# A change to a kernel

A Trainium2 kernel in raw Bass. Each change is traced through the code before it is run; then its result is given, and at the end why.

## The inputs

From the reference program:

~~~python
kernel_name = 'mk_lm_tower_d4_tok_ids512_r4_46eee4'
~~~

The reference program's inputs, by name, type and shape:

~~~text
x: int32 [2, 1024]
L0_tok_feature_table: float32 [121, 37]
L0_tok_special_embed: float32 [4, 128]
L0_tok_W1: float32 [37, 64]
L0_tok_b1: float32 [64]
L0_tok_W2: float32 [64, 128]
L0_tok_b2: float32 [128]
L0_attn_Wq: float32 [128, 128]
L0_attn_bq: float32 [128]
L0_attn_Wk: float32 [128, 128]
L0_attn_bk: float32 [128]
L0_attn_Wv: float32 [128, 128]
L0_attn_bv: float32 [128]
L0_ffn_fc1_w: float32 [512, 128]
L0_ffn_fc1_b: float32 [512]
L0_ffn_fc2_w: float32 [64, 512]
L0_ffn_fc2_b: float32 [64]
L1_attn_w_attn: float32 [128, 1544]
L1_attn_w_proj: float32 [512, 128]
L1_ffn_ln_g: float32 [128]
L1_ffn_ln_b: float32 [128]
L1_ffn_w_r: float32 [8, 128]
L1_ffn_b_r: float32 [8]
L1_ffn_W1: float32 [8, 128, 512]
L1_ffn_b1: float32 [8, 512]
L1_ffn_W2: float32 [8, 512, 128]
L1_ffn_b2: float32 [8, 128]
L2_attn_w_qkv: float32 [384, 128]
L2_attn_w_proj: float32 [128, 128]
L2_attn_b_proj: float32 [128]
L2_ffn_pos_w: float32 [128, 1, 3]
L2_ffn_pos_b: float32 [128]
L2_ffn_qkv_w: float32 [384, 128]
L2_ffn_qkv_b: float32 [384]
L2_ffn_wo_w: float32 [128, 128]
L2_ffn_wo_b: float32 [128]
L3_attn_Lambda_re: float32 [64]
L3_attn_Lambda_im: float32 [64]
L3_attn_B: float32 [64, 128, 2]
L3_attn_C: float32 [128, 64, 2]
L3_attn_D: float32 [128]
L3_attn_log_step: float32 [64]
L3_ffn_gate_w: float32 [128, 16]
L3_ffn_gate_b: float32 [16]
L3_ffn_shared_w1: float32 [128, 192]
L3_ffn_shared_b1: float32 [192]
L3_ffn_shared_w2: float32 [96, 128]
L3_ffn_shared_b2: float32 [128]
L3_ffn_shared_act: float32 [5]
L3_ffn_expert_w1: float32 [16, 128, 192]
L3_ffn_expert_b1: float32 [16, 192]
L3_ffn_expert_w2: float32 [16, 96, 128]
L3_ffn_expert_b2: float32 [16, 128]
L3_ffn_expert_act: float32 [16, 5]
~~~

## The kernel

This version passes the check below. Parts that the changes do not touch are left out, as marked.

~~~python
from contextlib import ExitStack
import numpy as np
import concourse.bass as bass
from concourse import mybir
F32 = mybir.dt.float32
I32 = mybir.dt.int32
ACT = mybir.ActivationFunctionType
ALU = mybir.AluOpType
AX = mybir.AxisListType
P = 128
D = 128
B = 2
S = 1024
N = B * S
TILES = N // P
CH = S // P
BF16 = mybir.dt.bfloat16
VOC = 121
EPS = 1e-5
BANK = 512
BIG = 1.0e30
FROM = 1
def signals(nc, m, prefix):
    def sem(name):
        m.signals.append(nc.alloc_semaphore(prefix + name))
        return m.signals[-1]
    return sem
def recycle(nc, m, w):
    nc.clear_and_free_semaphores(m.signals)
    m.signals = []
    nc.all_engine_barrier()
class Core:
    pass
def row(ap1d):
    return ap1d.rearrange("(a d) -> a d", a=1)
def col(ap1d):
# ... lines 37 to 43 stand in the diff
    out["ident"] = np.eye(P, dtype=np.float32)
    half, pos = D // 2, np.linspace(0.0, 1.0, D, dtype=np.float32) * np.float32(D // 2 - 1)
    i0 = np.clip(np.floor(pos).astype(np.int32), 0, half - 2)
    w = pos - i0.astype(np.float32)
    up = np.zeros((D, half), np.float32)
# ... lines 49 to 54 left out
    div = np.float32(2.0 * np.pi) / np.power(np.float32(S), np.arange(0, RET_D, 2, dtype=np.float32) / np.float32(RET_D))
    ang = np.arange(S, dtype=np.float32)[:, None] * div[None, :].astype(np.float32)
    freq = (np.arange(P) % RET_D) // 2
    out["ropecos"] = np.cos(ang).T[freq].astype(np.float32)
# ... lines 59 to 68 stand in the diff
        small = ctx.enter_context(nc.sbuf_tensor(f"{name}_small", [P, 8, TILES], F32))
        ps = ctx.enter_context(nc.psum_tensor(f"{name}_ps", [P, 4, BANK], F32))
        sem = signals(nc, m, f"{name}_")
        chain, var_ready, rstd_ready, normed, turned = (sem(x) for x in ("chain", "var_ready", "rstd_ready", "normed", "turned"))
# ... lines 73 to 75 left out
        block = ctx.enter_context(nc.Block())
        @block.vector
        def _(dve):
# ... lines 79 to 93 left out
            for t in range(TILES):
                if t % HALF == 0:
                    dve.wait_ge(rstd_ready, t // HALF + 1)
                dve.tensor_scalar(dst[:, t, :], src[:, t, :], mean[:, t:t + 1], rstd[:, t:t + 1],
                                  ALU.subtract, ALU.mult).then_inc(normed, 1)
        @block.gpsimd
        def _(pool):
            for k, of in enumerate(halves):
                pool.wait_ge(var_ready, k + 1)
                pool.tensor_tensor(rstd[:, of], small[:, 4, of], m.neghalf[:, of], ALU.pow).then_inc(rstd_ready, 1)
# ... lines 104 to 106 left out
        def _(pe):
            for t in range(TILES):
                pe.wait_ge(normed, t + 1)
                ins = pe.transpose(ps[:, t // 4, (t % 4) * P:(t % 4 + 1) * P], dst[:, t, :], m.ident)
                if t % 4 == 3:
                    ins.then_inc(turned, 1)
        @block.scalar
        def _(act):
            for g in range(TILES // 4):
                act.wait_ge(turned, g + 1)
                out = dstT[:, g * BANK:(g + 1) * BANK]
                if gain is None:
                    act.activation(out, ps[:, g, :], ACT.Copy)
                else:
                    act.activation(out, ps[:, g, :], ACT.Identity, bias=shift, scale=gain)
def load_stage(nc, m, w):
    with ExitStack() as ctx:
        def raw(name, shape, dt=F32):
            return ctx.enter_context(nc.sbuf_tensor(f"raw_{name}", shape, dt))
        sem = signals(nc, m, "")
# ... lines 127 to 156 left out
        jobs = [(raw_qkv0[:, c, :], m.wqkv0[:, c, :]) for c in range(3)]
# ... lines 158 to 167 left out
        block = ctx.enter_context(nc.Block())
        @block.scalar
        def _(act):
            for i, (_, dst) in enumerate(jobs):
                act.wait_ge(turned, i + 1)
                r, c = dst.shape
                act.activation(dst, ps[0:r, i % 8, 0:c], ACT.Copy).then_inc(copied, 1)
# ... lines 175 to 184 left out
def stage_l0_tables(nc, m, w):
    with ExitStack() as ctx:
        def sb(name, shape, dt=F32):
            return ctx.enter_context(nc.sbuf_tensor(f"l0_{name}", shape, dt))
        sem = signals(nc, m, "l0_")
        featT, hid = sb("featT", [37, VOC]), sb("hid", [64, VOC])
        gelu, emb, emb_n = sb("gelu", [VOC, D]), sb("emb", [VOC, D]), sb("emb_n", [VOC, D])
# ... lines 192 to 207 left out
        pe_step, act_step, dve_step, pool_step, special = (sem(x) for x in ("pe", "act", "dve", "pool", "special"))
        v_ones = sem("v_ones")
        SC = float(D) ** -0.5
        block = ctx.enter_context(nc.Block())
# ... lines 212 to 263 left out
        def _(sp):
            sp.wait_ge(dve_step, 1)
            sp.dma_start(emb[0:1, :], w["L0_tok_special_embed"][0:1, :]).then_inc(special, 16)
            sp.dma_start(emb[107:110, :], w["L0_tok_special_embed"][1:4, :]).then_inc(special, 16)
# ... lines 268 to 285 left out
            def link(ins):
                steps[0] += 1
                ins.then_inc(dve_step, 1)
                dve.wait_ge(dve_step, steps[0])
# ... lines 290 to 329 left out
def stage_l0_ffn(nc, m, w):
    NP = N // 2
    with ExitStack() as ctx:
        def sb(name, shape, dt=F32):
            return ctx.enter_context(nc.sbuf_tensor(f"l0f_{name}", shape, dt))
        sem = signals(nc, m, "l0f_")
        sT, hid = sb("sT", [P, NP]), sb("hid", [P, 4, NP])
# ... lines 337 to 344 left out
        hid_ready, hid_done, out_ready, out_done, dup = (sem(x) for x in ("hid_ready", "hid_done", "out_ready", "out_done", "dup"))
        change_ready, change_done = sem("change_ready"), sem("change_done")
        block = ctx.enter_context(nc.Block())
# ... lines 348 to 409 left out
        def sb(name, shape, dt=F32):
            return ctx.enter_context(nc.sbuf_tensor(f"l1_{name}", shape, dt))
# ... lines 412 to 418 left out
        r.pick = sb("pick", [P, RET_H, P], BF16)
# ... lines 420 to 425 left out
        def sb(name, shape, dt=F32):
            return ctx.enter_context(nc.sbuf_tensor(f"l1g_{name}", shape, dt))
        sem = signals(nc, m, "l1g_")
        x, u, w1, lw = (sb(k, [P, TILES * RET_H]) for k in ("x", "u", "w1", "lw"))
        spread = sb("spread", [P, TILES, SPLIT])
        LT, rest = sb("LT", [SPLIT, N]), sb("rest", [SPLIT, N])
        rows = sb("rows", [P, RET_H])
# ... lines 433 to 436 left out
        gates_ready, dve_step, act_step, pe_step = sem("gates_ready"), sem("dve_step"), sem("act_step"), sem("pe_step")
        v_ready, v_done, v_ones = sem("v_ready"), sem("v_done"), sem("v_ones")
        swapped, split_step = sem("swapped"), sem("split_step")
        block = ctx.enter_context(nc.Block())
# ... lines 441 to 506 left out
            def link(ins):
                steps[0] += 1
                ins.then_inc(dve_step, 1)
                dve.wait_ge(dve_step, steps[0])
# ... lines 511 to 555 left out
def l1_heads(nc, m, r):
# ... lines 557 to 560 left out
    with ExitStack() as ctx:
        def sb(name, shape, dt=F32):
            return ctx.enter_context(nc.sbuf_tensor(f"l1h_{name}", shape, dt))
        sem = signals(nc, m, "l1h_")
# ... lines 565 to 585 left out
        block = ctx.enter_context(nc.Block())
# ... lines 587 to 692 left out
        def _(dve):
# ... lines 694 to 696 left out
            with dve.Fori(0, B) as b:
# ... lines 698 to 771 left out
                for g in range(CH // 2):
                    yjob = 4 * RET_H + g
                    dve.wait_ge(y_filled, FROM + b * YJOBS + yjob + 1)
                    hh = m.h[:, bass.ds(b * CH + 2 * g, 2), :]
# ... lines 776 to 831 left out
def router(nc, m, r, name, E, wrT, extra):
    G = E + extra
    with ExitStack() as ctx:
        def sb(x, shape, dt=F32):
            return ctx.enter_context(nc.sbuf_tensor(f"{name}_{x}", shape, dt))
        sem = signals(nc, m, f"{name}_")
        lg, left, pick, kept = (sb(x, [P, TILES, E]) for x in ("lg", "left", "pick", "kept"))
        mx = sb("mx", [P, 3, TILES])
        ps_l = ctx.enter_context(nc.psum_tensor(f"{name}_ps_l", [P, BANK], F32))
        logits, exps, dve_step = sem("logits"), sem("exps"), sem("dve_step")
        block = ctx.enter_context(nc.Block())
        @block.tensor
        def _(pe):
            pe.wait_ge(r.s_router, r.n_router)
            pe.matmul(ps_l[:, 0:TILES * E].rearrange("p (t e) -> p t e", e=E), m.one[0:1, :],
                      r.b_r[:, :].unsqueeze(1).broadcast_to([1, TILES, E]), start=True, stop=False)
            for t in range(TILES):
                ins = pe.matmul(ps_l[:, t * E:(t + 1) * E], r.hT[:, t * P:(t + 1) * P], wrT, start=False, stop=(t == TILES - 1))
            ins.then_inc(logits, 1)
        @block.scalar
        def _(act):
            act.wait_ge(dve_step, 7)
            act.activation(r.gates[:, :, 0:E], lg[:, :, :], ACT.Exp).then_inc(exps, 1)
        @block.vector
        def _(dve):
            steps = [0]
            def link(ins):
                steps[0] += 1
                ins.then_inc(dve_step, 1)
                dve.wait_ge(dve_step, steps[0])
            def wide(x):
                return x.unsqueeze(2).broadcast_to([P, TILES, E])
            def take(k):
# ... lines 865 to 868 left out
                link(dve.tensor_tensor(pick[:, :, :], pick[:, :, :], wide(mx[:, 2, :]), ALU.is_equal))
            order = m.order[:, 16 - E:16].unsqueeze(1).broadcast_to([P, TILES, E])
            dve.wait_ge(logits, 1)
            link(dve.tensor_copy(left[:, :, :].rearrange("p t e -> p (t e)"), ps_l[:, 0:TILES * E]))
# ... lines 873 to 880 stand in the diff
            link(dve.tensor_reduce(mx[:, 0, :], r.gates[:, :, 0:E], AX.X, ALU.add))
            link(dve.reciprocal(mx[:, 0, :], mx[:, 0, :]))
            link(dve.tensor_tensor(r.gates[:, :, 0:E], r.gates[:, :, 0:E], wide(mx[:, 0, :]), ALU.mult))
# ... lines 884 to 1003 stand in the diff
            return ctx.enter_context(nc.sbuf_tensor(f"l1f_{name}", shape, dt))
# ... lines 1005 to 1016 stand in the diff
                sp.wait_ge(r.s_router, 48)
# ... lines 1018 to 1023 stand in the diff
    GROUPS = TILES // 4
    with ExitStack() as ctx:
        def sb(name, shape, dt=F32):
            return ctx.enter_context(nc.sbuf_tensor(f"l2_{name}", shape, dt))
        sem = signals(nc, m, "l2_")
# ... lines 1029 to 1032 left out
            def _(sp):
                sp.dma_start(b_proj[:, :], row(w["L2_attn_b_proj"])).then_inc(bias_in, 16)
# ... lines 1035 to 1045 left out
        ps_t = ctx.enter_context(nc.psum_tensor("l2_ps_t", [P, BANK], F32))
        ps_y = ctx.enter_context(nc.psum_tensor("l2_ps_y", [P, 2, BANK], F32))
        qkv_ready, qkv_in, qk_ready, qk_used, av_ready, dve_step, exps, normed, av_done = (
            sem(x) for x in ("qkv_ready", "qkv_in", "qk_ready", "qk_used", "av_ready", "dve_step", "exps", "normed", "av_done"))
        o_ready, o_turned, oT_in, spread, y_in, regrouped, yT_in, out_ready, out_used = (
            sem(x) for x in ("o_ready", "o_turned", "oT_in", "spread", "y_in", "regrouped", "yT_in", "out_ready", "out_used"))
        block = ctx.enter_context(nc.Block())
# ... lines 1053 to 1202 left out
        def sb(name, shape, dt=F32):
            return ctx.enter_context(nc.sbuf_tensor(f"t_{name}", shape, dt))
# ... lines 1205 to 1214 left out
        def sb(name, shape, dt=F32):
            return ctx.enter_context(nc.sbuf_tensor(f"tp_{name}", shape, dt))
        sem = signals(nc, m, "tp_")
# ... lines 1218 to 1220 left out
        ps_b = ctx.enter_context(nc.psum_tensor("tp_ps_b", [P, BANK], F32))
        loaded, dve_step, pool_step, v_ready, v_done, b_ready = (
            sem(x) for x in ("loaded", "dve_step", "pool_step", "v_ready", "v_done", "b_ready"))
        block = ctx.enter_context(nc.Block())
        @block.sync
        def _(sp):
            sp.dma_start(posw[:, :], w["L2_ffn_pos_w"].rearrange("d a k -> d (a k)")).then_inc(loaded, 16)
            sp.dma_start(posb[:, :], col(w["L2_ffn_pos_b"]), allow_slow_non_contiguous=True).then_inc(loaded, 16)
            sp.dma_start(r.qkvb[:, :], row(w["L2_ffn_qkv_b"])).then_inc(loaded, 16)
            sp.dma_start(r.wo_b[:, :], row(w["L2_ffn_wo_b"])).then_inc(loaded, 16)
            sp.wait_ge(loaded, 64)
# ... lines 1232 to 1256 left out
        def _(act):
            for t in range(CH):
                act.wait_ge(v_ready, t + 1)
                act.activation(r.v[:, t, :, 0:TW], ps_v[:, t % 2, 0:D].rearrange("p (h d) -> p h d", h=TH), ACT.Copy).then_inc(v_done, 1)
# ... lines 1261 to 1263 left out
            def link(ins):
                steps[0] += 1
                ins.then_inc(dve_step, 1)
                dve.wait_ge(dve_step, steps[0])
# ... lines 1268 to 1277 left out
def topk_attend(nc, m, r):
    SC = float(D) ** -0.5
# ... lines 1280 to 1283 left out
        def sb(name, shape, dt=F32):
            return ctx.enter_context(nc.sbuf_tensor(f"ta_{name}", shape, dt))
        sem = signals(nc, m, "ta_")
# ... lines 1287 to 1297 left out
        ps_t = ctx.enter_context(nc.psum_tensor("ta_ps_t", [P, S], F32))
# ... lines 1299 to 1303 left out
        s_ready, s_free, first_out, left_ready, left_exp, kept, turned, exT_in = (
            sem(x) for x in ("s_ready", "s_free", "first_out", "left_ready", "left_exp", "kept", "turned", "exT_in"))
# ... lines 1306 to 1308 left out
        block = ctx.enter_context(nc.Block())
# ... lines 1310 to 1418 left out
            def turn(at, i):
                act.wait_ge(turned, at.item0 + (i + 1))
                act.activation(exT[:, i % 2, :, :].rearrange("p j q -> p (j q)"), ps_t[:, :], ACT.Copy).then_inc(exT_in, 1)
# ... lines 1422 to 1531 left out
    def sb(name, shape, dt=F32):
        return ctx.enter_context(nc.sbuf_tensor(f"l3_{name}", shape, dt))
    r = Core()
    r.w1, r.w2, r.v1, r.v2, r.dd = (sb(x, [P, P]) for x in ("w1", "w2", "v1", "v2", "dd"))
# ... lines 1536 to 1543 left out
        def sb(name, shape, dt=F32):
            return ctx.enter_context(nc.sbuf_tensor(f"l3p_{name}", shape, dt))
        small = sb("small", [P, 32])
        r.B, r.C, r.D = sb("B", [ST, D, 2]), sb("C", [P, ST, 2]), sb("D", [P, 1])
# ... lines 1548 to 1555 left out
        ps_b = ctx.enter_context(nc.psum_tensor("l3p_ps_b", [P, BANK], F32))
        ps_c = ctx.enter_context(nc.psum_tensor("l3p_ps_c", [P, BANK], F32))
        sem = signals(nc, m, "l3p_")
        dve_step, act_step, outs, turned, x_ready = (sem(k) for k in ("dve_step", "act_step", "outs", "turned", "x_ready"))
# ... lines 1560 to 1562 left out
        ROUND = 12582912.0
        PI_BELOW = 3.1415925
        block = ctx.enter_context(nc.Block())
# ... lines 1566 to 1616 left out
            def link(ins):
                steps[0] += 1
                ins.then_inc(dve_step, 1)
                dve.wait_ge(dve_step, steps[0])
# ... lines 1621 to 1662 left out
def ssm_run(nc, m, r):
    JOBS = N // BANK
    with ExitStack() as ctx:
        def sb(name, shape, dt=F32):
            return ctx.enter_context(nc.sbuf_tensor(f"l3r_{name}", shape, dt))
        sem = signals(nc, m, "l3r_")
# ... lines 1669 to 1673 left out
        bu_ready, bu_used, z_ready, y_ready, u_ready, v_ready, out_ready, out_used = (
            sem(k) for k in ("bu_ready", "bu_used", "z_ready", "y_ready", "u_ready", "v_ready", "out_ready", "out_used"))
        block = ctx.enter_context(nc.Block())
        @block.tensor
        def _(pe):
            def drive(j):
# ... lines 1680 to 1682 left out
                pe.matmul(ps_2[:, j % 2, :], r.w2[:, :], m.xnT[:, j * BANK:(j + 1) * BANK], start=True, stop=True).then_inc(bu_ready, 1)
# ... lines 1684 to 1698 left out
        def _(dve):
            def add(j):
                dve.wait_ge(out_ready, j + 1)
                hh = m.h[:, 4 * j:4 * j + 4, :]
                dve.tensor_tensor(hh, hh, ps_o[:, j % 2, :].rearrange("p (t d) -> p t d", t=4), ALU.add).then_inc(out_used, 1)
            for j in range(JOBS):
# ... lines 1705 to 1712 left out
                dve.tensor_tensor_scan(y[:, j, :], r.fade[:, 0:1].broadcast_to([P, BANK]), z[:, k, :], start, ALU.mult, ALU.add)\
                   .then_inc(y_ready, 1)
                dve.wait_ge(y_ready, j + 1)
# ... lines 1716 to 1722 left out
        def _(pool):
            for j in range(JOBS):
                k, c = j % 2, slice((j % 2) * BANK, (j % 2 + 1) * BANK)
                pool.wait_ge(y_ready, j + 1)
                if j >= 2:
                    pool.wait_ge(out_ready, j - 1)
                pool.tensor_tensor(v[:, k, :], y[:, j, :], r.sin[:, c], ALU.mult).then_inc(v_ready, 1)
L3_E, L3_I = 16, 96
def stage_l3_ffn(nc, m, w):
    G = L3_E + 1
    with ExitStack() as ctx:
# ... lines 1734 to 1740 stand in the diff
        r.clamp = sb("clamp", [P, G, 2])
        r.limit = sb("limit", [P, 2, 2, G])
        r.b2_dram, r.b2_shared = w["L3_ffn_expert_b2"], row(w["L3_ffn_shared_b2"])
        sem = signals(nc, m, "l3f_")
        r.s_router, r.n_router = sem("router"), 32
        r.s_par, r.n_par = sem("par"), 64
        with nc.Block() as block:
            @block.sync
            def _(sp):
                sp.dma_start(r.gate_w[:, :], w["L3_ffn_gate_w"]).then_inc(r.s_router, 16)
                sp.dma_start(r.b_r[:, :], row(w["L3_ffn_gate_b"])).then_inc(r.s_router, 16)
                sp.dma_start(r.raw_act[:, 0:L3_E, :], w["L3_ffn_expert_act"].rearrange("(o e) a -> o e a", o=1)
                             .broadcast_to([P, L3_E, 5])).then_inc(r.s_par, 16)
                sp.dma_start(r.raw_act[:, L3_E, :], row(w["L3_ffn_shared_act"]).broadcast_to([P, 5])).then_inc(r.s_par, 16)
                sp.dma_start(r.raw_b1[0:L3_E, :], w["L3_ffn_expert_b1"]).then_inc(r.s_par, 16)
                sp.dma_start(r.raw_b1[L3_E:G, :], row(w["L3_ffn_shared_b1"])).then_inc(r.s_par, 16)
# ... lines 1757 to 1760 left out
def l3_expert_scalars(nc, m, r):
    G = L3_E + 1
    with ExitStack() as ctx:
        size, ex = (ctx.enter_context(nc.sbuf_tensor(f"l3s_{x}", [P, G, 2], F32)) for x in ("size", "ex"))
        ps = ctx.enter_context(nc.psum_tensor("l3s_ps", [P, BANK], F32))
        sem = signals(nc, m, "l3s_")
        turned, dve_step, act_step = (sem(x) for x in ("turned", "dve_step", "act_step"))
        block = ctx.enter_context(nc.Block())
        @block.tensor
        def _(pe):
            pe.wait_ge(r.s_par, r.n_par)
            pairs = r.raw_b1[:, :].rearrange("e (i two) -> e i two", two=2)
            for k in range(2):
                ins = pe.transpose(ps[0:L3_I, k * G:(k + 1) * G], pairs[:, :, k], m.ident[0:G, 0:G])
            ins.then_inc(turned, 1)
        @block.scalar
        def _(act):
            act.wait_ge(dve_step, 1)
            act.activation(ex[:, :, :], size[:, :, :], ACT.Exp, scale=-1.0).then_inc(act_step, 1)
            act.wait_ge(dve_step, 2)
            act.activation(ex[:, :, :], ex[:, :, :], ACT.Ln).then_inc(act_step, 1)
        @block.vector
        def _(dve):
            steps = [0]
            def link(ins):
                steps[0] += 1
                ins.then_inc(dve_step, 1)
                dve.wait_ge(dve_step, steps[0])
# ... lines 1789 to 1803 left out
def l3_experts(nc, m, r, w):
    G, GROUPS = L3_E + 1, 4
    UNITS = 2 * GROUPS
    LOOPS = L3_E // 2
    with ExitStack() as ctx:
        def sb(name, shape, dt=F32):
            return ctx.enter_context(nc.sbuf_tensor(f"l3e_{name}", shape, dt))
        sem = signals(nc, m, "l3e_")
        w1, w2 = sb("w1", [P, 2, 2 * L3_I]), sb("w2", [L3_I, 2, D])
        gate, sig, up_, te = (sb(x, [L3_I, GROUPS, BANK]) for x in ("gate", "sig", "up", "te"))
        gT, b2 = sb("gT", [G, N]), sb("b2", [G, D])
        prime = sb("prime", [P, 1])
        ps_g = ctx.enter_context(nc.psum_tensor("l3e_ps_g", [P, 2, BANK], F32))
        ps_u = ctx.enter_context(nc.psum_tensor("l3e_ps_u", [P, 2, BANK], F32))
        ps_d = ctx.enter_context(nc.psum_tensor("l3e_ps_d", [P, 2, BANK], F32))
        w1_in, w2_in = [sem("w1_in0"), sem("w1_in1")], [sem("w2_in0"), sem("w2_in1")]
        g_ready, u_ready, g_out, u_out, clipped, sig_ready, t1_ready, te_ready, down_ready, down_free = (
            sem(k) for k in ("g_ready", "u_ready", "g_out", "u_out", "clipped", "sig_ready", "t1_ready", "te_ready",
                             "down_ready", "down_free"))
        b2_in, gates_turned, gates_in, bias_ready, bias_added = (
            sem(x) for x in ("b2_in", "gates_turned", "gates_in", "bias_ready", "bias_added"))
        gates_scaled = sem("gates_scaled")
        gates_banks = [ps_g[0:G, 0, :], ps_g[0:G, 1, :], ps_u[0:G, 0, :], ps_u[0:G, 1, :]]
        block = ctx.enter_context(nc.Block())
        @block.sync
        def _(sp):
            def load(k, w1_src, w2_src, units):
                sp.wait_ge(u_ready, FROM + units)
                sp.dma_start(w1[:, k, :], w1_src).then_inc(w1_in[k], 16)
                sp.wait_ge(down_ready, FROM + units)
                sp.dma_start(w2[:, k, :], w2_src).then_inc(w2_in[k], 16)
# ... lines 1835 to 1933 left out
        def _(dve):
# ... lines 1935 to 1941 left out
            def add(it, u):
                g, n, e = u % GROUPS, it * UNITS + u, it * 2 + u // GROUPS
                dve.wait_ge(down_free, n + 1)
                dve.wait_ge(down_ready, FROM + n + 1)
                for t in range(4):
                    hh = m.h[:, 4 * g + t, :]
                    ins = dve.scalar_tensor_tensor(hh, ps_d[:, u % 2, t * P:(t + 1) * P], r.gates[:, 4 * g + t, bass.ds(e, 1)], hh,
                                                   ALU.mult, ALU.add)
                ins.then_inc(down_free, 1)
            dve.wait_ge(gates_turned, 4)
            dve.tensor_tensor(r.gates[:, :, :], r.gates[:, :, :], r.raw_act[:, :, 1].unsqueeze(1).broadcast_to([P, TILES, G]),
                              ALU.mult).then_inc(gates_scaled, 1)
            for g in range(4):
                dve.wait_ge(bias_ready, g + 1)
                hh = m.h[:, 4 * g:4 * g + 4, :]
                dve.tensor_tensor(hh, hh, ps_d[:, g % 2, :].rearrange("p (t d) -> p t d", t=4), ALU.add).then_inc(bias_added, 1)
            dve.wait_ge(gates_scaled, 1)
            dve.wait_ge(bias_added, 4)
            dve.sem_inc(down_free, 2)
            for u in range(3):
                clip(0, u)
            with dve.Fori(0, LOOPS) as it:
                for u in range(UNITS):
                    clip(it, u + 3)
                    add(it, u)
# ... lines 1967 to 1972 stand in the diff
    m.consts = sb("consts", [P, sum(CONST_COLS.values())])
    at, part = 0, {}
    for name, width in CONST_COLS.items():
        part[name] = m.consts[:, at:at + width]
# ... lines 1977 to 1983 stand in the diff
    m.w1f, m.fc1_b, m.fc2_b = sb("w1f", [P, 512]), sb("fc1_b", [P, 4]), sb("fc2_b", [1, 64])
    m.wqkv2, m.wproj2, m.wqkv3, m.wo = sb("wqkv2", [P, 3, D]), sb("wproj2", [P, D]), sb("wqkv3", [P, 3, D]), sb("wo", [P, D])
    m.wrT = sb("wrT", [P, 8])
    m.w_attn, m.w_proj1 = sb("w_attn", [P, 3 * HD + RET_H]), sb("w_proj1", [P, 4, D])
# ... lines 1988 to 1991 left out
    def sb(name, shape, dt=F32):
        return ctx.enter_context(nc.sbuf_tensor(name, shape, dt))
# ... lines 1994 to 2001 left out
def tower(nc, w, out, l0=stage_l0, stages=(stage_l1_attn, stage_l1_ffn, recycle, stage_l2_attn, stage_l2_ffn, recycle,
                                           stage_l3_attn, stage_l3_ffn)):
    with ExitStack() as ctx:
        m = Core()
        m.signals = []
# ... lines 2007 to 2017 left out
                def _(pool):
                    pool.memset(m.neghalf[:, :], -0.5)
            load_stage(nc, m, w)
            l0(nc, m, w)
        for stage in stages:
            stage(nc, m, w)
        with nc.semaphore("stored") as stored, nc.Block() as block:
            @block.sync
            def _(sp):
                sp.dma_start(out.rearrange("b (t p) d -> p (b t) d", p=P), m.h[:, :, :]).then_inc(stored, 16)
                sp.wait_ge(stored, 16)
# ... lines 2029 to 2041 left out
~~~

## The check

Each version is built for the chip and then run in the instruction-level simulator with its race detector on. The run must end, and the outputs must be finite and agree with the reference within bounds. A version can fail by a data race, a semaphore race, a deadlock, NaN or inf, wrong values, a read of memory that it has not written, or a refusal by the build. The simulator fills memory that was never written with NaN and refuses most reads of bytes that still belong to an earlier tile. The race detector takes semaphore waits and drains, with what follows from them, as order. Queue order serves between TensorE's matmuls and transposes, except in the row-tile case below; on another engine it does not order a compute instruction's write after an earlier compute instruction's read, whatever the distance. It also counts as data races, when nothing orders them, two engines on one PSUM bank and 32-partition quadrant, reads included; two matmuls from different row tiles of one tiling mode into one bank and quadrant; and two Pool instructions in which different Q7 cores both read or both write the same 16 partitions, the cores being counted from each operand's start partition. A wait on an engine's compute instruction covers its earlier compute instructions. Most reads of SBUF or PSUM bytes last written under another tensor's name are refused, padding included.

## Change 1, to the kernel above

~~~diff
--- before.py
+++ after.py
@@ -37,7 +37,7 @@
     return ap1d.rearrange("(d a) -> d a", a=1)
 RET_H, RET_D = 8, 64
 CONST_COLS = {"ident": 128, "interp": 128, "pairmean": 128, "one": 128, "pid": 1, "quarter": 4, "order": 16,
-              "expand": 256, "ropecos": S, "ropesin": S}
+              "expand": 256, "before": 128, "firsts": 32, "ropecos": S, "ropesin": S}
 FIRST_CONSTS = sum(CONST_COLS.values()) - 2 * S
 def constants():
     out = {}
@@ -59,10 +59,13 @@
     out["ropesin"] = np.sin(ang).T[freq].astype(np.float32)
     tok = np.arange(2 * P).reshape(1, 2, P)
     out["expand"] = (np.arange(P).reshape(P, 1, 1) == tok // 2).astype(np.float32).reshape(P, 256)
+    out["before"] = np.triu(np.ones((P, P), np.float32), 1)
+    out["firsts"] = np.broadcast_to(np.arange(32, dtype=np.float32) * P, (P, 32))
     out["pid"] = np.arange(P, dtype=np.float32)[:, None]
     out["quarter"] = (np.arange(P)[:, None] // 32 == np.arange(4)[None, :]).astype(np.float32)
     out["order"] = np.broadcast_to(np.arange(16, 0, -1, dtype=np.float32), (P, 16))
     return np.ascontiguousarray(np.concatenate([out[k] for k in CONST_COLS], axis=1), dtype=np.float32)
+L1_BLOCKS = 23
 def layernorm(nc, m, name, src, dst, dstT, gain=None, shift=None):
     with ExitStack() as ctx:
         stats = ctx.enter_context(nc.sbuf_tensor(f"{name}_stats", [P, TILES, 6], F32))
@@ -873,8 +876,12 @@
             take(0)
             link(dve.tensor_tensor(lg[:, :, :], left[:, :, :], wide(mx[:, 0, :]), ALU.subtract))
             dve.tensor_copy(kept[:, :, :], pick[:, :, :])
+            if r.picks is not None:
+                dve.tensor_copy(r.picks[:, 0, :, :], pick[:, :, :])
             link(dve.scalar_tensor_tensor(left[:, :, :], pick[:, :, :], -BIG, left[:, :, :], ALU.mult, ALU.add))
             take(1)
+            if r.picks is not None:
+                dve.tensor_copy(r.picks[:, 1, :, :], pick[:, :, :])
             link(dve.tensor_tensor(kept[:, :, :], kept[:, :, :], pick[:, :, :], ALU.add))
             dve.wait_ge(exps, 1)
             link(dve.tensor_tensor(r.gates[:, :, 0:E], r.gates[:, :, 0:E], kept[:, :, :], ALU.mult))
@@ -884,120 +891,215 @@
             if extra:
                 dve.memset(r.gates[:, :, E:G], 1.0)
 def l1_experts(nc, m, r):
-    E, GROUPS = 8, 4
-    UNITS = 2 * GROUPS
-    LOOPS = E // 2
+    E, NB = 8, L1_BLOCKS
+    ALL = B * NB
+    STAGES = 3
     with ExitStack() as ctx:
         def sb(name, shape, dt=F32):
             return ctx.enter_context(nc.sbuf_tensor(f"l1e_{name}", shape, dt))
         sem = signals(nc, m, "l1e_")
-        w1, w2, b1 = sb("w1", [P, 2, 512]), sb("w2", [P, 2, 4, D]), sb("b1", [P, 2, 4])
+        w1 = sb("w1", [P, STAGES, 512])
+        w2_all, b1_all = sb("w2_all", [P, E, 4 * D]), sb("b1_all", [P, E, 4])
+        w2, b1 = sb("w2", [P, STAGES, 4 * D]), sb("b1", [P, STAGES, 4])
         gT, b2 = sb("gT", [E, N]), sb("b2", [E, D])
-        hid = sb("hid", [P, 2, 4, BANK])
+        x, xT = sb("x", [P, 4, D]), sb("xT", [P, 2, P])
+        pre, hid = sb("pre", [P, 2, 4, P]), sb("hid", [P, 2, 4, P])
+        y = sb("y", [P, 4, D])
+        back = sb("back", [P, B, CH, 2, D])
         prime = sb("prime", [P, 1])
-        ps_u = ctx.enter_context(nc.psum_tensor("l1e_ps_u", [P, 4, BANK], F32))
+        rows_dram = r.rows_dram
+        outs_dram = [nc.dram_tensor(f"l1e_outs{b}", (NB * P, D), F32).ap() for b in range(B)]
+        ps_x = ctx.enter_context(nc.psum_tensor("l1e_ps_x", [P, 2, BANK], F32))
+        ps_u = ctx.enter_context(nc.psum_tensor("l1e_ps_u", [P, 2, BANK], F32))
         ps_d = ctx.enter_context(nc.psum_tensor("l1e_ps_d", [P, 2, BANK], F32))
-        w1_in, w2_in = [sem("w1_in0"), sem("w1_in1")], [sem("w2_in0"), sem("w2_in1")]
-        up_ready, hid_ready, down_ready, down_free = sem("up_ready"), sem("hid_ready"), sem("down_ready"), sem("down_free")
-        b2_in, gates_turned, gates_in, bias_ready, bias_added = (
-            sem(x) for x in ("b2_in", "gates_turned", "gates_in", "bias_ready", "bias_added"))
-        xn_added = sem("xn_added")
+        ps_b = ctx.enter_context(nc.psum_tensor("l1e_ps_b", [P, 2, BANK], F32))
+        w1_in = [sem(f"w1_in{k}") for k in range(STAGES)]
+        x_in = [sem(f"x_in{k}") for k in range(4)]
+        scattered, stored = [sem(f"scattered{b}") for b in range(B)], [sem(f"stored{b}") for b in range(B)]
+        gathered = [[sem(f"gathered{b}_{g}") for g in range(4)] for b in range(B)]
+        w2_in, b2_in, w2_staged = sem("w2_in"), sem("b2_in"), sem("w2_staged")
+        x_turned, xT_ready, up_ready, pre_ready, hid_ready, down_ready, y_ready = (
+            sem(k) for k in ("x_turned", "xT_ready", "up_ready", "pre_ready", "hid_ready", "down_ready", "y_ready"))
+        gates_turned, gates_in, bias_ready, bias_added, xn_added = (
+            sem(k) for k in ("gates_turned", "gates_in", "bias_ready", "bias_added", "xn_added"))
+        h_step = sem("h_step")
         block = ctx.enter_context(nc.Block())
         @block.sync
         def _(sp):
-            def load(k, e, units):
-                sp.wait_ge(up_ready, FROM + units * 4)
-                sp.wait_ge(hid_ready, FROM + units * 4)
-                sp.dma_start(w1[:, k, :], r.W1_dram[bass.ds(e, 1), :, :].rearrange("e p f -> p (e f)")).then_inc(w1_in[k], 16)
-                sp.dma_start(b1[:, k, :], r.b1_dram[bass.ds(e, 1), :].rearrange("e (c p) -> p (e c)", p=P),
-                             allow_slow_non_contiguous=True).then_inc(w1_in[k], 16)
-                sp.wait_ge(down_ready, FROM + units)
-                sp.dma_start(w2[:, k, :, :], r.W2_dram[bass.ds(e, 1), :, :].rearrange("e (c p) d -> p (e c) d", p=P)).then_inc(w2_in[k], 16)
-            load(0, 0, 0)
+            def load(n):
+                e = sp.value_load(r.owner[0:1, n // NB, n % NB:n % NB + 1], min_val=0, max_val=E - 1)
+                if n >= STAGES:
+                    sp.wait_ge(up_ready, n - STAGES + 1)
+                sp.dma_start(w1[:, n % STAGES, :], r.W1_dram[bass.ds(e, 1), :, :].rearrange("e p f -> p (e f)")).then_inc(w1_in[n % STAGES], 16)
+            def rows(n):
+                if n % NB == 0:
+                    sp.wait_ge(scattered[n // NB], 16 * 2 * CH)
+                if n >= 4:
+                    sp.wait_ge(x_turned, n - 3)
+                sp.dma_start(x[:, n % 4, :], rows_dram[n // NB][(n % NB) * P:(n % NB + 1) * P, :]).then_inc(x_in[n % 4], 16)
+            def store(n):
+                sp.wait_ge(y_ready, n + 1)
+                sp.dma_start(outs_dram[n // NB][(n % NB) * P:(n % NB + 1) * P, :], y[:, n % 4, :]).then_inc(stored[n // NB], 16)
+            sp.dma_start(w2_all[:, :, :].rearrange("p e (c d) -> p e c d", c=4), r.W2_dram.rearrange("e (c p) d -> p e c d", p=P)).then_inc(w2_in, 16)
+            sp.dma_start(b1_all[:, :, :], r.b1_dram.rearrange("e (c p) -> p e c", p=P), allow_slow_non_contiguous=True).then_inc(w2_in, 16)
             sp.dma_start(b2[:, :], r.b2_dram).then_inc(b2_in, 16)
-            with sp.Fori(0, LOOPS - 1) as it:
-                load(1, it * 2 + 1, it * UNITS)
-                load(0, it * 2 + 2, it * UNITS + GROUPS)
-            load(1, E - 1, (LOOPS - 1) * UNITS)
+            load(0)
+            load(1)
+            for n in range(3):
+                rows(n)
+            for n in range(ALL):
+                if n + 2 < ALL:
+                    load(n + 2)
+                if n + 3 < ALL:
+                    rows(n + 3)
+                if n >= 1:
+                    store(n - 1)
+            store(ALL - 1)
+        @block.gpsimd
+        def _(pool):
+            def scatter(b, t, k):
+                pool.indirect_dma_start(rows_dram[b], bass.IndirectOffsetOnAxis(r.slot[:, k, b * CH + t:b * CH + t + 1], axis=0),
+                                        r.hn[:, b * CH + t, :], None).then_inc(scattered[b], 16)
+            def gather(b, t, k):
+                pool.indirect_dma_start(back[:, b, t, k, :], None, outs_dram[b],
+                                        bass.IndirectOffsetOnAxis(r.slot[:, k, b * CH + t:b * CH + t + 1], axis=0)).then_inc(gathered[b][t // 2], 16)
+            def stage(n):
+                e = pool.value_load(r.owner[0:1, n // NB, n % NB:n % NB + 1], min_val=0, max_val=E - 1)
+                if n >= STAGES:
+                    pool.wait_ge(down_ready, n - STAGES + 1)
+                pool.tensor_copy(b1[:, n % STAGES, :].unsqueeze(1), b1_all[:, bass.ds(e, 1), :])
+                pool.tensor_copy(w2[:, n % STAGES, :].unsqueeze(1), w2_all[:, bass.ds(e, 1), :]).then_inc(w2_staged, 1)
+            jobs = [(t, k) for t in range(CH) for k in range(2)]
+            pool.wait_ge(r.s_cleared, 16 * B)
+            for t, k in jobs:
+                scatter(0, t, k)
+            pool.wait_ge(w2_in, 32)
+            for n in range(NB):
+                stage(n)
+                if n >= 2 and n - 2 < len(jobs):
+                    scatter(1, *jobs[n - 2])
+            for n in range(NB, ALL):
+                stage(n)
+                if n == NB + 4:
+                    pool.wait_ge(stored[0], 16 * NB)
+                if n >= NB + 4 and n - NB - 4 < len(jobs):
+                    gather(0, *jobs[n - NB - 4])
+            pool.wait_ge(stored[1], 16 * NB)
+            for t, k in jobs:
+                gather(1, t, k)
         @block.tensor
         def _(pe):
-            def up(it, u):
-                k, g, n = (u // GROUPS) % 2, u % GROUPS, it * UNITS + u
-                if g == 0:
-                    pe.wait_ge(w1_in[k], (it + u // UNITS) * 32 + 32)
+            def turn(n):
+                pe.wait_ge(x_in[n % 4], 16 * (n // 4 + 1))
+                if n >= 2:
+                    pe.wait_ge(xT_ready, n - 1)
+                pe.transpose(ps_x[:, n % 2, 0:P], x[:, n % 4, :], m.ident).then_inc(x_turned, 1)
+            def up(n):
+                pe.wait_ge(w1_in[n % STAGES], 16 * (n // STAGES + 1))
+                pe.wait_ge(xT_ready, n + 1)
+                if n >= 2:
+                    pe.wait_ge(pre_ready, n - 1)
                 for c in range(4):
-                    if isinstance(n, int) and n == 0:
-                        pe.wait_ge(gates_in, c + 1)
-                    pe.wait_ge(hid_ready, FROM + (it * (UNITS * 4) + (4 * u + c - 3)) if u >= 1 else FROM)
-                    pe.matmul(ps_u[:, c, :], w1[:, k, c * P:(c + 1) * P], r.hT[:, g * BANK:(g + 1) * BANK], start=True,
-                              stop=True).then_inc(up_ready, 1)
-            def down(it, u):
-                k, g, n = u // GROUPS, u % GROUPS, it * UNITS + u
-                if g == 0:
-                    pe.wait_ge(w2_in[k], it * 16 + 16)
-                pe.wait_ge(hid_ready, FROM + (n * 4 + 4))
-                pe.wait_ge(down_free, n + 1)
-                for t in range(4):
-                    for c in range(4):
-                        ins = pe.matmul(ps_d[:, u % 2, t * P:(t + 1) * P], hid[:, u % 2, c, t * P:(t + 1) * P], w2[:, k, c, :],
-                                        start=(c == 0), stop=(c == 3))
+                    ins = pe.matmul(ps_u[:, n % 2, c * P:(c + 1) * P], w1[:, n % STAGES, c * P:(c + 1) * P], xT[:, n % 2, :],
+                                    start=True, stop=True)
+                ins.then_inc(up_ready, 1)
+            def down(n):
+                pe.wait_ge(w2_staged, n + 1)
+                pe.wait_ge(hid_ready, n + 1)
+                if n >= 2:
+                    pe.wait_ge(y_ready, n - 1)
+                for c in range(4):
+                    ins = pe.matmul(ps_d[:, n % 2, 0:D], hid[:, n % 2, c, :], w2[:, n % STAGES, c * D:(c + 1) * D],
+                                    start=(c == 0), stop=(c == 3))
                 ins.then_inc(down_ready, 1)
-            for signal in (up_ready, down_ready):
-                pe.sem_inc(signal, FROM)
+            banks = [ps_u[0:E, 0, :], ps_u[0:E, 1, :], ps_d[0:E, 0, :], ps_d[0:E, 1, :]]
             for t in range(TILES):
-                ins = pe.transpose(ps_u[0:E, t // 4, (t % 4) * P:(t % 4 + 1) * P], r.gates[:, t, :], m.ident)
+                ins = pe.transpose(banks[t // 4][:, (t % 4) * P:(t % 4 + 1) * P], r.gates[:, t, :], m.ident)
                 if t % 4 == 3:
                     ins.then_inc(gates_turned, 1)
-            up(0, 0)
             pe.wait_ge(b2_in, 16)
             for t in range(TILES):
                 g = t // 4
-                if g >= 2 and t % 4 == 0:
-                    pe.wait_ge(bias_added, g - 1)
-                ins = pe.matmul(ps_d[:, g % 2, (t % 4) * P:(t % 4 + 1) * P], gT[:, t * P:(t + 1) * P], b2[:, :], start=True, stop=True)
+                if t % 4 == 0:
+                    pe.wait_ge(gates_in, g + 1)
+                    if g >= 2:
+                        pe.wait_ge(bias_added, g - 1)
+                ins = pe.matmul(ps_b[:, g % 2, (t % 4) * P:(t % 4 + 1) * P], gT[:, t * P:(t + 1) * P], b2[:, :], start=True, stop=True)
                 if t % 4 == 3:
                     ins.then_inc(bias_ready, 1)
-            with pe.Fori(0, LOOPS - 1) as it:
-                for u in range(UNITS):
-                    up(it, u + 1)
-                    down(it, u)
-            for u in range(UNITS):
-                if u + 1 < UNITS:
-                    up(LOOPS - 1, u + 1)
-                down(LOOPS - 1, u)
+            turn(0)
+            turn(1)
+            up(0)
+            for n in range(ALL):
+                if n + 2 < ALL:
+                    turn(n + 2)
+                if n + 1 < ALL:
+                    up(n + 1)
+                down(n)
         @block.scalar
         def _(act):
+            def flip(n):
+                act.wait_ge(x_turned, n + 1)
+                if n >= 2:
+                    act.wait_ge(up_ready, n - 1)
+                act.activation(xT[:, n % 2, :], ps_x[:, n % 2, 0:P], ACT.Identity, bias=r.ln_b[:, 0:1], scale=r.ln_g[:, 0:1]).then_inc(xT_ready, 1)
+            def gelu(n):
+                act.wait_ge(pre_ready, n + 1)
+                if n >= 2:
+                    act.wait_ge(down_ready, n - 1)
+                act.activation(hid[:, n % 2, :, :], pre[:, n % 2, :, :], ACT.Gelu).then_inc(hid_ready, 1)
             act.activation(prime[:, :], m.pid, ACT.Gelu)
-            act.sem_inc(hid_ready, FROM)
+            banks = [ps_u[0:E, 0, :], ps_u[0:E, 1, :], ps_d[0:E, 0, :], ps_d[0:E, 1, :]]
             for g in range(4):
                 act.wait_ge(gates_turned, g + 1)
-                act.activation(gT[:, g * BANK:(g + 1) * BANK], ps_u[0:E, g, :], ACT.Copy).then_inc(gates_in, 1)
-            with act.Fori(0, LOOPS) as it:
-                for u in range(UNITS):
-                    act.wait_ge(down_ready, FROM + it * UNITS + max(u - 1, 0))
-                    for c in range(4):
-                        act.wait_ge(up_ready, FROM + (it * (UNITS * 4) + (4 * u + c + 1)))
-                        act.activation(hid[:, u % 2, c, :], ps_u[:, c, :], ACT.Gelu, bias=b1[:, u // 4, c:c + 1]).then_inc(hid_ready, 1)
+                act.activation(gT[:, g * BANK:(g + 1) * BANK], banks[g], ACT.Copy).then_inc(gates_in, 1)
+            flip(0)
+            flip(1)
+            for n in range(ALL):
+                gelu(n)
+                if n + 2 < ALL:
+                    flip(n + 2)
         @block.vector
         def _(dve):
+            def bias(n):
+                dve.wait_ge(up_ready, n + 1)
+                dve.wait_ge(w2_staged, n + 1)
+                if n >= 2:
+                    dve.wait_ge(hid_ready, n - 1)
+                dve.tensor_tensor(pre[:, n % 2, :, :], ps_u[:, n % 2, :].rearrange("p (c s) -> p c s", c=4),
+                                  b1[:, n % STAGES, :].unsqueeze(2).broadcast_to([P, 4, P]), ALU.add).then_inc(pre_ready, 1)
+            def keep(n):
+                dve.wait_ge(down_ready, n + 1)
+                if n >= 4:
+                    dve.wait_ge(stored[(n - 4) // NB], 16 * ((n - 4) % NB + 1))
+                dve.tensor_copy(y[:, n % 4, :], ps_d[:, n % 2, 0:D]).then_inc(y_ready, 1)
+            def combine(b, t):
+                hh = m.h[:, b * CH + t, :]
+                for k in range(2):
+                    dve.scalar_tensor_tensor(hh, back[:, b, t, k, :], r.share[:, k, b * CH + t:b * CH + t + 1], hh,
+                                             ALU.mult, ALU.add).then_inc(h_step, 1)
+                    dve.wait_ge(h_step, 2 * (b * CH + t) + k + 1)
             dve.tensor_tensor(m.h[:, :, :], m.h[:, :, :], m.xn[:, :, :], ALU.add).then_inc(xn_added, 1)
             dve.wait_ge(xn_added, 1)
             for g in range(4):
                 dve.wait_ge(bias_ready, g + 1)
                 hh = m.h[:, 4 * g:4 * g + 4, :]
-                dve.tensor_tensor(hh, hh, ps_d[:, g % 2, :].rearrange("p (t d) -> p t d", t=4), ALU.add).then_inc(bias_added, 1)
+                dve.tensor_tensor(hh, hh, ps_b[:, g % 2, :].rearrange("p (t d) -> p t d", t=4), ALU.add).then_inc(bias_added, 1)
             dve.wait_ge(bias_added, 4)
-            dve.sem_inc(down_free, 2)
-            with dve.Fori(0, LOOPS) as it:
-                for u in range(UNITS):
-                    k, g, n = u // GROUPS, u % GROUPS, it * UNITS + u
-                    dve.wait_ge(down_free, n + 1)
-                    dve.wait_ge(down_ready, FROM + (n + 1))
-                    for t in range(4):
-                        hh = m.h[:, 4 * g + t, :]
-                        ins = dve.scalar_tensor_tensor(hh, ps_d[:, u % 2, t * P:(t + 1) * P],
-                                                       r.gates[:, 4 * g + t, bass.ds(it * 2 + k, 1)], hh, ALU.mult, ALU.add)
-                    ins.then_inc(down_free, 1)
+            bias(0)
+            for n in range(ALL):
+                if n + 1 < ALL:
+                    bias(n + 1)
+                keep(n)
+                after = n - (ALL - 4)
+                if after >= 0:
+                    dve.wait_ge(gathered[0][after], 64)
+                    combine(0, 2 * after)
+                    combine(0, 2 * after + 1)
+            for t in range(CH):
+                if t % 2 == 0:
+                    dve.wait_ge(gathered[1][t // 2], 64)
+                combine(1, t)
 def stage_l1_ffn(nc, m, w):
     with ExitStack() as ctx:
         def sb(name, shape, dt=F32):
@@ -1005,12 +1107,24 @@
         r = Core()
         r.hn, r.hT = sb("hn", [P, TILES, D]), sb("hT", [P, N])
         r.gates = sb("gates", [P, TILES, 8])
+        r.picks, r.share = sb("picks", [P, 2, TILES, 8]), sb("share", [P, 2, TILES])
+        r.slot, r.owner = sb("slot", [P, 2, TILES], I32), sb("owner", [P, B, L1_BLOCKS], I32)
         r.b_r, r.ln_g, r.ln_b = sb("b_r", [1, 8]), sb("ln_g", [P, 1]), sb("ln_b", [P, 1])
         r.b2_dram, r.b1_dram, r.W1_dram, r.W2_dram = w["L1_ffn_b2"], w["L1_ffn_b1"], w["L1_ffn_W1"], w["L1_ffn_W2"]
         r.s_router, r.n_router = signals(nc, m, "l1f_")("router"), 48
+        r.rows_dram = [nc.dram_tensor(f"l1f_rows{b}", (L1_BLOCKS * P, D), F32).ap() for b in range(B)]
+        r.s_cleared, zeroed = signals(nc, m, "l1f_")("cleared"), signals(nc, m, "l1f_")("zeroed")
+        zero = sb("zero", [P, D])
         with nc.Block() as block:
+            @block.gpsimd
+            def _(pool):
+                pool.memset(zero[:, :], 0.0).then_inc(zeroed, 1)
             @block.sync
             def _(sp):
+                sp.wait_ge(zeroed, 1)
+                for b in range(B):
+                    sp.dma_start(r.rows_dram[b].rearrange("(n p) d -> p n d", p=P),
+                                 zero[:, :].unsqueeze(1).broadcast_to([P, L1_BLOCKS, D])).then_inc(r.s_cleared, 16)
                 sp.dma_start(r.b_r[:, :], row(w["L1_ffn_b_r"])).then_inc(r.s_router, 16)
                 sp.dma_start(r.ln_g[:, :], col(w["L1_ffn_ln_g"]), allow_slow_non_contiguous=True).then_inc(r.s_router, 16)
                 sp.dma_start(r.ln_b[:, :], col(w["L1_ffn_ln_b"]), allow_slow_non_contiguous=True).then_inc(r.s_router, 16)
@@ -1018,6 +1132,7 @@
         layernorm(nc, m, "ln_l1f", m.h, m.xn, None)
         layernorm(nc, m, "ln_l1g", m.xn, r.hn, r.hT, gain=r.ln_g[:, 0:1], shift=r.ln_b[:, 0:1])
         router(nc, m, r, "l1r", 8, m.wrT[:, :], 0)
+        slots(nc, m, r, "l1s", 8, L1_BLOCKS)
         l1_experts(nc, m, r)
 def stage_l2_attn(nc, m, w):
     H, HW, ROLL = 8, 16, 32
@@ -1734,7 +1849,7 @@
         def sb(name, shape, dt=F32):
             return ctx.enter_context(nc.sbuf_tensor(f"l3f_{name}", shape, dt))
         r = Core()
-        r.hT, r.gates = m.xnT, sb("gates", [P, TILES, G])
+        r.hT, r.gates, r.picks = m.xnT, sb("gates", [P, TILES, G]), None
         r.gate_w, r.b_r = sb("gate_w", [P, L3_E]), sb("b_r", [1, L3_E])
         r.raw_act, r.raw_b1 = sb("raw_act", [P, G, 5]), sb("raw_b1", [G, 2 * L3_I])
         r.bias = sb("bias", [L3_I, 2, G])
@@ -1967,6 +2082,71 @@
             clip(LOOPS, 3)
             for u in range(GROUPS):
                 add(LOOPS, u)
+def slots(nc, m, r, name, E, blocks):
+    with ExitStack() as ctx:
+        def sb(x, shape, dt=F32):
+            return ctx.enter_context(nc.sbuf_tensor(f"{name}_{x}", shape, dt))
+        sem = signals(nc, m, f"{name}_")
+        kept, where = sb("kept", [P, TILES, E]), sb("where", [P, 2, TILES, E])
+        tot, cum = sb("tot", [P, B, E, CH]), sb("cum", [P, B, E, CH])
+        again, again_e = sb("again", [P, B, E, CH]), sb("again_e", [P, B, E])
+        size, end, start = (sb(x, [P, B, E]) for x in ("size", "end", "start"))
+        below = sb("below", [P, B, blocks, E])
+        slot, owner = sb("slot", [P, 2, TILES]), sb("owner", [P, B, blocks])
+        ps_r = ctx.enter_context(nc.psum_tensor(f"{name}_ps_r", [P, BANK], F32))
+        ps_t = ctx.enter_context(nc.psum_tensor(f"{name}_ps_t", [P, BANK], F32))
+        ranked, dve_step, resets = sem("ranked"), sem("dve_step"), sem("resets")
+        block = ctx.enter_context(nc.Block())
+        ROUND = 12582912.0
+        @block.tensor
+        def _(pe):
+            pe.wait_ge(dve_step, 1)
+            pe.matmul(ps_t[:, 0:TILES * E], m.one, kept[:, :, :].rearrange("p t e -> p (t e)"), start=True, stop=True).then_inc(ranked, 1)
+            pe.matmul(ps_r[:, 0:TILES * E], m.before, kept[:, :, :].rearrange("p t e -> p (t e)"), start=True, stop=True).then_inc(ranked, 1)
+        @block.gpsimd
+        def _(pool):
+            pool.memset(again[:, :, :, :], 1.0).then_inc(resets, 1)
+            pool.memset(again_e[:, :, :], 1.0).then_inc(resets, 1)
+            pool.wait_ge(resets, 2)
+            pool.memset(again[:, :, :, 0:1], 0.0).then_inc(resets, 1)
+            pool.memset(again_e[:, :, 0:1], 0.0).then_inc(resets, 1)
+        @block.vector
+        def _(dve):
+            steps = [0]
+            def link(ins):
+                steps[0] += 1
+                ins.then_inc(dve_step, 1)
+                dve.wait_ge(dve_step, steps[0])
+            def flat(x):
+                return x.rearrange("p b e t -> p (b e t)") if len(x.shape) == 4 else x.rearrange("p b e -> p (b e)")
+            link(dve.tensor_tensor(kept[:, :, :], r.picks[:, 0, :, :], r.picks[:, 1, :, :], ALU.add))
+            for k in range(2):
+                ins = dve.tensor_tensor(where[:, k, :, :], r.picks[:, k, :, :], r.gates[:, :, 0:E], ALU.mult)
+            link(ins)
+            link(dve.tensor_reduce(r.share[:, :, :], where[:, :, :, :], AX.X, ALU.add))
+            dve.wait_ge(ranked, 1)
+            link(dve.tensor_copy(tot[:, :, :, :], ps_t[:, 0:TILES * E].rearrange("p (b t e) -> p b e t", b=B, e=E)))
+            dve.wait_ge(resets, 4)
+            link(dve.tensor_tensor_scan(flat(cum[:, :, :, :]), flat(again[:, :, :, :]), flat(tot[:, :, :, :]), 0.0, ALU.mult, ALU.add))
+            link(dve.tensor_scalar(size[:, :, :], cum[:, :, :, CH - 1], 1.0 / P, 63.5 / P, ALU.mult, ALU.add))
+            link(dve.tensor_scalar(size[:, :, :], size[:, :, :], ROUND, None, ALU.add))
+            link(dve.tensor_scalar(size[:, :, :], size[:, :, :], ROUND, float(P), ALU.subtract, ALU.mult))
+            link(dve.tensor_tensor_scan(flat(end[:, :, :]), flat(again_e[:, :, :]), flat(size[:, :, :]), 0.0, ALU.mult, ALU.add))
+            link(dve.tensor_tensor(start[:, :, :], end[:, :, :], size[:, :, :], ALU.subtract))
+            dve.tensor_tensor(below[:, :, :, :], end[:, :, :].unsqueeze(2).broadcast_to([P, B, blocks, E]),
+                              m.firsts[:, 0:blocks].unsqueeze(1).unsqueeze(3).broadcast_to([P, B, blocks, E]), ALU.is_le)
+            link(dve.tensor_tensor(cum[:, :, :, :], cum[:, :, :, :], tot[:, :, :, :], ALU.subtract))
+            link(dve.tensor_tensor(cum[:, :, :, :], cum[:, :, :, :], start[:, :, :].unsqueeze(3).broadcast_to([P, B, E, CH]), ALU.add))
+            dve.wait_ge(ranked, 2)
+            link(dve.tensor_tensor(kept[:, :, :].rearrange("p (b t) e -> p b t e", b=B), cum[:, :, :, :].rearrange("p b e t -> p b t e"),
+                                   ps_r[:, 0:TILES * E].rearrange("p (b t e) -> p b t e", b=B, e=E), ALU.add))
+            for k in range(2):
+                ins = dve.tensor_tensor(where[:, k, :, :], r.picks[:, k, :, :], kept[:, :, :], ALU.mult)
+            link(ins)
+            link(dve.tensor_reduce(slot[:, :, :], where[:, :, :, :], AX.X, ALU.add))
+            dve.tensor_copy(r.slot[:, :, :], slot[:, :, :])
+            link(dve.tensor_reduce(owner[:, :, :], below[:, :, :, :], AX.X, ALU.add))
+            dve.tensor_scalar(r.owner[:, :, :], owner[:, :, :], float(E - 1), None, ALU.min)
 def tower_memory(nc, m, ctx):
     def sb(name, shape, dt=F32):
         return ctx.enter_context(nc.sbuf_tensor(name, shape, dt))
@@ -1977,7 +2157,7 @@
         at += width
     m.ident, m.interp, m.pairmean, m.one = (part[x] for x in ("ident", "interp", "pairmean", "one"))
     m.ropecos, m.ropesin, m.expand, m.pid = (part[x] for x in ("ropecos", "ropesin", "expand", "pid"))
-    m.quarter, m.order = part["quarter"], part["order"]
+    m.quarter, m.order, m.before, m.firsts = part["quarter"], part["order"], part["before"], part["firsts"]
     m.h, m.xn, m.xnT = sb("h", [P, TILES, D]), sb("xn", [P, TILES, D]), sb("xnT", [P, N])
     m.neghalf = sb("neghalf", [P, TILES])
     m.wqkv0, m.fc1T, m.fc2T = sb("wqkv0", [P, 3, D]), sb("fc1T", [P, 4, D]), sb("fc2T", [P, 4, 64])
~~~

### Trace

1. Hunks in order.
- Constants: adds `before` (128 columns) and `firsts` (32), so `consts` grows 640 B per partition; `L1_BLOCKS = 23`.
- Router: two unlinked copies of `pick` into `r.picks`.
- `l1_experts`: rewritten as 46 sorted blocks. New DRAM `rows_dram` and `outs_dram`; 8 PSUM banks (`ps_x`, `ps_u`, `ps_d`, `ps_b`); rings of 3 (`w1`, `w2`, `b1`), of 4 (`x`, `y`) and of 2 (`xT`, `pre`, `hid`); semaphores `x_in[4]`, `w1_in[3]`, `scattered[2]`, `stored[2]`, `gathered[2][4]` and others.
- `stage_l1_ffn`: new buffers, a zero fill of `rows_dram`, a call to `slots`. L3: `picks` is None.
- `slots`: new stage that computes `share`, `slot` and `owner`. Memory: names `m.before` and `m.firsts`.

2. Router. Could `take(1)` overwrite `pick` under the copy into `r.picks[:, 0]`? The next instruction is a `link(...)` on `left`, and a wait on an engine's compute instruction covers its earlier compute instructions. The second copy is followed by the linked addition into `kept`. No link is added, so ScalarE's `dve_step, 7` keeps its meaning. Both copies are covered.

3. Is 23 enough? Per batch there are 2048 picks over 8 experts. The sum of ceilings is at most (2048 + 8·127)/128 = 23.9, hence 23. Rounding: c=128 gives 1.496, rounded to 1; c=129 gives 1.504, rounded to 2; c=0 gives 0. Adding `ROUND` is stored in fp32 before the subtraction, so the rounding happens.

4. `slots` arithmetic. `before[k,m]` is 1 for k<m, so `ps_r` holds the rank within a tile. `cum` is scanned in (b, e, t) order with `again` zero at t=0; minus `tot` it is the exclusive prefix; `start` is then added. `end` resets at e=0. For block 0 with expert 0 nonempty, no `end` is ≤ 0, so the owner is 0. Empty tail blocks give 8, clamped to 7. Slots within a batch are therefore unique, because a token's two picks are different experts.

5. `slots` order. The reset memsets wait for `resets` 2 before rewriting; VectorE waits for 4. The matmuls wait for `dve_step` 1, which covers `kept`. `kept` is rewritten after `ranked` 2, when both matmuls have read it. The two matmuls use different banks, and VectorE reads `ps_t` after `ranked` 1 while TensorE writes `ps_r`. `below` and the copy to `r.slot` are each covered by the next link. No fault here.

6. Zero fill and scatter. The fill waits for `zeroed` 1; Pool waits for `s_cleared` 32, the total of both DMAs. Sixteen scatters then add 256 to `scattered[0]`, and SP waits for 16·2·8 = 256, the full total. Each scatter writes distinct rows by step 4. How the detector treats indirect addresses is not printed; the actual rows do not overlap. All 23 blocks of `outs_dram[b]` are stored before the gathers.

7. Space. The expert stage adds roughly 6+16+6+8+0.5+2+1+4+4+2+16 = 65.5 KiB, beside about 19 KiB of stage buffers and visible residents well below 100 KiB; this is far from 208 KiB. PSUM is exactly 2+2+2+2 = 8 banks.

8. TensorE inputs. `turn(4)` uses `x[0]`: `rows(4)` waits for `x_turned` 1, so the old read is over, and `x_in[0]` has at most one DMA in flight. `load(3)` waits for `up_ready` 1, after `up(0)` consumed `w1_in[0]` at 16. Each of these two rings has a semaphore per slot, so neither wait can be met by another slot's DMA.

9. Double buffers. `turn(n)` waits for `xT_ready` n-1, i.e. `flip(n-2)`; `flip(n)` waits for `up_ready` n-1; `up(n)` waits for `pre_ready` n-1; `bias(n)` for `hid_ready` n-1; `gelu(n)` for `down_ready` n-1; `down(n)` for `y_ready` n-1. For n=2 every one waits for 1, the finish of use 0. The gate transposes use `ps_u` and `ps_d`, but TensorE passes `gates_in` 4 before `up(0)`. These close.

10. Weight staging. `stage(3)` waits for `down_ready` 1; `down(0)` followed `hid_ready`, which followed `bias(0)`, so `w2[0]` and `b1[0]` are free. The unlinked `b1` copy is covered by `w2_staged` on the next copy. `w2_in` is waited for at 32, its total.

11. Deadlock? SP's `rows(23)` is met at n=20 and needs 16 scatters of batch 1; the last is after `stage(17)`, needing `down_ready` 15. Pool's wait for `stored[0]` 368 comes after `stage(27)`; `store(22)` is in SP iteration 23, needing `up_ready` 23 and `y_ready` 23. VectorE's `combine` at n=42 needs gathers issued at Pool n=27..30; the last gather is at n=42, before VectorE's n=45. No cycle.

12. The `y` ring. Store: `sp.dma_start(outs_dram..., y[:, n % 4, :]).then_inc(stored[n // NB], 16)`. Reuse: `dve.wait_ge(stored[(n - 4) // NB], 16 * ((n - 4) % NB + 1))`. Here one semaphore serves four slots. Does anything hold `store(1)` until `store(0)` has landed? SP waits before it for `up_ready`, `x_turned` and `y_ready` 2; none depends on `stored`. VectorE's `keep(0..3)` do not wait for `stored` either. So no wait on `stored` keeps stores 0, 1, 2 and 3 apart before `keep(4)` waits for `stored[0] >= 16`.

13. Can other increments meet that wait? The Trainium skill's DMA page, under why a DMA increments its semaphore by 16, says that the engines of one DMA finish independently, and that two in-flight DMAs sharing a semaphore can let the wait for the first pass on the second's partial counts. It asks for one semaphore per in-flight slot. If `store(0)` could be at 12 and `store(1)` at 4 there, the wait for 16 would pass while part of `y[:, 0, :]` is unread, and `keep(4)` would write it.

14. Middle and last trips. `keep(20)` waits for `stored[0]` 272, while stores 18 and 19 may also be in flight: the same sharing of one semaphore. `keep(45)` waits for `stored[1]` 16·(41-23+1) = 304 with stores 42 to 44 possibly issued. Pool's waits for 368 are totals and sound, as are `gathered` at 64, four gathers per semaphore.

15. The rest. In `combine`, `h_step` counts 1 to 32 in order, each step waited. `bias_added` 4 precedes it. `xn_added` precedes the bias additions. These hold.

16. Weighing: the arithmetic, rings and deadlock checks hold. The one fault found is `stored[b]` shared by overlapping stores and waited for at intermediate multiples, first at `keep(4)`. The forecast is a semaphore race there, with a data race on `y[:, 0, :]` as its consequence. The remaining doubts are whether the checker credits queue order among SP's stores, and the builder's treatment of the indirect DMAs.

Verdict before the run: it fails with a semaphore race (chance of passing: 24 in 100).

### Result

The version passed the check. It also gave the right result on a Trainium2 chip.

## Why change 1 passed

A near version produced NaN or inf:

~~~text
NonfiniteError: l1e_rows has 14592 nan elements, 89.0625%
~~~

From that version to this one (the hunks that bear on the fault; 2 others are left out):

~~~diff
--- before.py
+++ after.py
@@ -908,6 +908,6 @@
         back = sb("back", [P, B, CH, 2, D])
         prime = sb("prime", [P, 1])
-        rows_dram = nc.dram_tensor("l1e_rows", (ALL * P, D), F32).ap()
-        outs_dram = nc.dram_tensor("l1e_outs", (ALL * P, D), F32).ap()
+        rows_dram = r.rows_dram
+        outs_dram = [nc.dram_tensor(f"l1e_outs{b}", (NB * P, D), F32).ap() for b in range(B)]
         ps_x = ctx.enter_context(nc.psum_tensor("l1e_ps_x", [P, 2, BANK], F32))
         ps_u = ctx.enter_context(nc.psum_tensor("l1e_ps_u", [P, 2, BANK], F32))
@@ -937,8 +937,8 @@
                 if n >= 4:
                     sp.wait_ge(x_turned, n - 3)
-                sp.dma_start(x[:, n % 4, :], rows_dram[n * P:(n + 1) * P, :]).then_inc(x_in[n % 4], 16)
+                sp.dma_start(x[:, n % 4, :], rows_dram[n // NB][(n % NB) * P:(n % NB + 1) * P, :]).then_inc(x_in[n % 4], 16)
             def store(n):
                 sp.wait_ge(y_ready, n + 1)
-                sp.dma_start(outs_dram[n * P:(n + 1) * P, :], y[:, n % 4, :]).then_inc(stored[n // NB], 16)
+                sp.dma_start(outs_dram[n // NB][(n % NB) * P:(n % NB + 1) * P, :], y[:, n % 4, :]).then_inc(stored[n // NB], 16)
             sp.dma_start(w2_all[:, :, :].rearrange("p e (c d) -> p e c d", c=4), r.W2_dram.rearrange("e (c p) d -> p e c d", p=P)).then_inc(w2_in, 16)
             sp.dma_start(b1_all[:, :, :], r.b1_dram.rearrange("e (c p) -> p e c", p=P), allow_slow_non_contiguous=True).then_inc(w2_in, 16)
@@ -971,4 +971,5 @@
                 pool.tensor_copy(w2[:, n % STAGES, :].unsqueeze(1), w2_all[:, bass.ds(e, 1), :]).then_inc(w2_staged, 1)
             jobs = [(t, k) for t in range(CH) for k in range(2)]
+            pool.wait_ge(r.s_cleared, 16 * B)
             for t, k in jobs:
                 scatter(0, t, k)
@@ -1112,7 +1113,17 @@
         r.b2_dram, r.b1_dram, r.W1_dram, r.W2_dram = w["L1_ffn_b2"], w["L1_ffn_b1"], w["L1_ffn_W1"], w["L1_ffn_W2"]
         r.s_router, r.n_router = signals(nc, m, "l1f_")("router"), 48
+        r.rows_dram = [nc.dram_tensor(f"l1f_rows{b}", (L1_BLOCKS * P, D), F32).ap() for b in range(B)]
+        r.s_cleared, zeroed = signals(nc, m, "l1f_")("cleared"), signals(nc, m, "l1f_")("zeroed")
+        zero = sb("zero", [P, D])
         with nc.Block() as block:
+            @block.gpsimd
+            def _(pool):
+                pool.memset(zero[:, :], 0.0).then_inc(zeroed, 1)
             @block.sync
             def _(sp):
+                sp.wait_ge(zeroed, 1)
+                for b in range(B):
+                    sp.dma_start(r.rows_dram[b].rearrange("(n p) d -> p n d", p=P),
+                                 zero[:, :].unsqueeze(1).broadcast_to([P, L1_BLOCKS, D])).then_inc(r.s_cleared, 16)
                 sp.dma_start(r.b_r[:, :], row(w["L1_ffn_b_r"])).then_inc(r.s_router, 16)
                 sp.dma_start(r.ln_g[:, :], col(w["L1_ffn_ln_g"]), allow_slow_non_contiguous=True).then_inc(r.s_router, 16)
~~~

The easiest place to break is the padding of the sorted blocks. Each batch has 23·128 = 2944 rows in `rows_dram[b]`, but its 16 scatters write only 2048, so 896 rows get no token. `rows(n)` still loads whole blocks into `x`.

What keeps that right is the fill of both tensors, `zero[:, :].unsqueeze(1).broadcast_to([P, L1_BLOCKS, D])`. The fill starts after `sp.wait_ge(zeroed, 1)`. Pool holds the first scatter with `pool.wait_ge(r.s_cleared, 16 * B)`, which is 32, the total of the two fills. SP then waits for `scattered[n // NB]` at 256, also a total. So a padding row holds zeros, and a token row is written after the fill.

The near version allocates `l1e_rows` and has no fill and no such wait. Its message counts 14592 NaN elements, 89.0625 % of 16384, which is one block of 128 × 128. That is 114 rows never written, beside 14 scattered ones. The rule comes from the check: memory never written is NaN. The message names the tensor; that the reader is the block load in `rows` is likely, from the size.

Padding rows are computed and stored, but no `r.slot` names them, so no gather fetches them.

The trace in hindsight. Step 16 and the verdict decided wrongly. From `dve.wait_ge(stored[(n - 4) // NB], 16 * ((n - 4) % NB + 1))`, quoted in step 12, they forecast that the checker would report two stores in flight on one semaphore. The check reported nothing, and the one chip result was right. Neither shows that the overlap occurred, nor that the page's rule is void. Why the checker accepts the wait is not printed; step 16 named queue order among SP's stores as a doubt and still ranked the fault first.

Step 6 recounted the fill and its waits correctly but never asked what the 896 unscattered rows would hold. That `rows` reads whole blocks while only 2048 rows are scattered shows the fill to be essential. Step 7 left the residents as an estimate, without harm.

To carry over. When a change scatters rows into padded blocks and then loads whole blocks, count the rows no scatter writes, and find the fill and the full-count waits that order fill, scatter and load. Keep a hazard that a skill page describes apart from a forecast that the checker reports it.
